# A change to a kernel

A Trainium2 kernel in raw Bass. Each change is traced through the code before it is run; then its result is given, and at the end why.

## The inputs

From the reference program:

~~~python
kernel_name = 'mk_conv_seq_d2_conv_nchw64_b81aa8'
~~~

The reference program's inputs, by name, type and shape:

~~~text
x: float32 [16, 64, 192, 192]
L0_conv_Ws: float32 [9, 64]
L0_conv_bs: float32 [9]
L0_conv_W1: float32 [12, 64]
L0_conv_b1: float32 [12]
L0_conv_W2: float32 [576, 12]
L0_conv_b2: float32 [576]
L0_conv_std_ch: float32 [576]
L0_conv_Wc: float32 [64, 64, 3, 3]
L0_conv_bc: float32 [64]
L1_conv_sw1: float32 [9, 64]
L1_conv_sb1: float32 [9]
L1_conv_sstd1: float32 [9]
L1_conv_cw1_1: float32 [12, 64]
L1_conv_cb1_1: float32 [12]
L1_conv_cw2_1: float32 [576, 12]
L1_conv_cb2_1: float32 [576]
L1_conv_cstd1: float32 [576]
L1_conv_sw2: float32 [9, 64]
L1_conv_sb2: float32 [9]
L1_conv_sstd2: float32 [9]
L1_conv_cw1_2: float32 [12, 64]
L1_conv_cb1_2: float32 [12]
L1_conv_cw2_2: float32 [576, 12]
L1_conv_cb2_2: float32 [576]
L1_conv_cstd2: float32 [576]
~~~

## The kernel

This version passes the check below. Parts that the changes do not touch are left out, as marked.

~~~python
from contextlib import ExitStack
import numpy as np
import concourse.bass as bass
from concourse import mybir
F32 = mybir.dt.float32
BF16 = mybir.dt.bfloat16
ALU = mybir.AluOpType
ACT = mybir.ActivationFunctionType
AX_X = mybir.AxisListType.X
ds = bass.ds
IMAGES, C, H, W = 16, 64, 192, 192
TAPS, MID = 9, 12
P = 128
HALVES = 2
HROWS = H // HALVES
PITCH = W + 1
IMG = (HROWS + 2) * PITCH + 2
ROWS = 4
TILE = ROWS * W
TILES = HROWS // ROWS
CHUNK = TILE // 2
PPITCH = 256
PARTS = 3
FILTERS = PARTS * HALVES * TAPS
DDFS = 3
PER_IMAGE = DDFS * TILES
PIECE = 2 * ROWS
PIECES = HROWS // PIECE
QUARTERS = 4
BORDERS = 4
SLOPE = 0.1
EPS = 1e-10
TINY = 2.0 ** -63
STD_SPATIAL = 1.4142135623730951 / 3
CF_STEPS = 5
PRIMED = 2
RESIDUAL = "residual"
ADDED = ((1, 2, 3, 4, 5, 6, 7), (1, 3, 4, 6, 7), (RESIDUAL, 1, 3, 4, 6, 7))
SLOTS = ({1: 2, 2: 3, 3: 4, 4: 5, 5: 6, 6: 7, 7: 8}, {1: 2, 3: 3, 4: 4, 6: 2, 7: 3, 5: 7, 8: 8})
TAP2_SLOTS = (5, 6)
ADDS = tuple(len(a) for a in ADDED)
SHARED = TILES - 2
PAIRS = H // 2
HPAIRS = PAIRS // 2
BLOCKS = 6
CONV_GROUPS = TILES
STORES = CONV_GROUPS + 1
HOME = STORES * 2 * 16
MEAN_PARTS = PIECES + 2 * CONV_GROUPS + 1
def ddf_stack_kernel(nc, x, wspatial_in, bspatial_in, w1_in, b1_in, w2_in, tabs_in, wconv_in, bconv_in,
                     ident_in, wvar_in, wcopy_in, masks_in, out):
    ctx = ExitStack()
    nc.disable_value_cache = True
    with ctx:
        def sb(name, shape, dt=F32):
            return ctx.enter_context(nc.sbuf_tensor(name, shape, dt))
        def pb(name, shape):
            return ctx.enter_context(nc.psum_tensor(name, shape, F32))
        def sem(name):
            return ctx.enter_context(nc.semaphore(name))
        img_a = sb("img_a", [P, IMG])
        img_b = sb("img_b", [P, IMG])
        prod = sb("prod", [P, 9, TILE])
        wcopy_f32 = prod[:, 0:2, :].rearrange("p a n -> p (a n)")[:, 0:TAPS * P]
        result = sb("result", [P, 2, TILE])
        conv_pairs = sb("conv_pairs", [P, HALVES, CHUNK])
        conv_rows = sb("conv_rows", [P, TILE])
        squares = sb("squares", [P, CHUNK])
        rstd = sb("rstd", [P, CHUNK])
        high = sb("high", [P, CHUNK], BF16)
        middle = sb("middle", [P, CHUNK], BF16)
        filters = sb("filters", [P, 2, CHUNK], BF16)
        wfilt = sb("wfilt", [P, DDFS, 2, P])
        wvar = sb("wvar", [P, P])
        ident = sb("ident", [P, P])
        wcopy = sb("wcopy", [P, TAPS, P], BF16)
        wconv = sb("wconv", [P, BLOCKS, P])
        bconv = sb("bconv", [P, 1])
        w1 = sb("w1", [P, DDFS, 32])
        b1 = sb("b1", [32 * DDFS, 1])
        w2 = sb("w2", [32 * DDFS, TAPS, C])
        tabs = sb("tabs", [P, 3, DDFS, TAPS])
        masks = sb("masks", [P, 4])
        wspatial = sb("wspatial", [P, DDFS, TAPS])
        wmean = sb("wmean", [P, DDFS])
        bspatial = sb("bspatial", [1, DDFS, TAPS])
        bmean = sb("bmean", [1, DDFS])
        brow = prod[0:1, 8, 0:DDFS * P].rearrange("p (d m) -> p d m", d=DDFS)
        bcol = sb("bcol", [P, DDFS])
        sums = sb("sums", [P, TILES])
        mean_parts = sb("mean_parts", [P, MEAN_PARTS])
        x_sums = mean_parts[:, 0:PIECES]
        pooled = sb("pooled", [P, 1])
        hidden = sb("hidden", [32 * DDFS, 1])
        cf_raw = sb("cf_raw", [P, TAPS])
        w2_mean = prod[0:32 * DDFS, 7, 0:C]
        b2_mean = sb("b2_mean", [P, DDFS])
        cf_sq = sb("cf_sq", [P, TAPS])
        cf_var = sb("cf_var", [P, 1])
        cf_std = sb("cf_std", [P, 1])
        cf_inv = sb("cf_inv", [P, 1])
        cf = sb("cf", [P, TAPS])
        spread = [pb(f"spread{i}", [P, ROWS * PPITCH]) for i in range(2)]
        acc = pb("acc", [P, ROWS * PPITCH])
        p_filt = pb("p_filt", [P, 512])
        p_var = pb("p_var", [P, 512])
        normed = p_var[:, 0:CHUNK]
        rest = normed
        p_hidden = spread[1][:, 0:1]
        p_cf = spread[1][:, 2 * PPITCH:2 * PPITCH + TAPS]
        consts_in = sem("consts_in")
        zeroed = sem("zeroed")
        prep = sem("prep")
        channel_prep = sem("channel_prep")
        bias_rows = sem("bias_rows")
        bias_psum = sem("bias_psum")
        weights_ready = sem("weights_ready")
        x_first = [sem(f"x_first{i}") for i in range(QUARTERS)]
        x_in = sem("x_in")
        x_summed = sem("x_summed")
        edge_zeroed = sem("edge_zeroed")
        paired = [sem(f"paired{i}") for i in range(2)]
        halo_a = sem("halo_a")
        halo_b = sem("halo_b")
        filt_ready = sem("filt_ready")
        squares_ready = sem("squares_ready")
        var_ready = sem("var_ready")
        inv_step = sem("inv_step")
        normed_ready = sem("normed_ready")
        high_ready = sem("high_ready")
        rest_ready = sem("rest_ready")
        middle_ready = sem("middle_ready")
        split_ready = sem("split_ready")
        spread_ready = sem("spread_ready")
        product_ready = sem("product_ready")
# ... lines 136 to 152 left out
        def added(im, ddf, i=0):
            return im * (TILES * sum(ADDS)) + (TILES * sum(ADDS[:ddf]) + PRIMED) + i * ADDS[ddf]
        def rows(img, r, count, dv):
            return img[:, ds(r * PITCH + dv, count * PITCH)].rearrange("p (r w) -> p r w", w=PITCH)[:, :, 0:W]
        def psum_rows(t, r=0, count=ROWS):
            return t[:, r * PPITCH:(r + count) * PPITCH].rearrange("p (r w) -> p r w", w=PPITCH)[:, :, 0:W]
        def flat(t):
            return t.rearrange("p (r w) -> p r w", w=W)
        def zero_borders(eng, img):
            last = (HROWS + 1) * PITCH
            for part in (img[:, 0:last + PITCH].rearrange("p (r w) -> p r w", w=PITCH)[:, :, 0:1],
                         img[:, last + PITCH:IMG], img[:, 1:PITCH], img[:, last + 1:last + PITCH]):
                eng.memset(part, 0.0).then_inc(zeroed, 1)
        def half_groups(k):
            return 2 * ({0: CONV_GROUPS - 2, CONV_GROUPS - 1: CONV_GROUPS - 1}.get(k, k - 1) if isinstance(k, int)
                        else k - 1)
        def stores(k):
            return {0: CONV_GROUPS - 2, CONV_GROUPS - 1: STORES - 1}.get(k, k - 1) if isinstance(k, int) else k - 1
        def started(i, first):
            return not isinstance(i, int) or i >= first
        def tiles(eng, step, peeled=2, opened=False):
            if not opened:
                step(0, 0, 0, edge=True)
            step(1, 0, 1, edge=True)
            if peeled == 4:
                step(2, 1, 0)
                step(3, 1, 1)
            for pair in range(peeled // 2, TILES // 2 - 1):
                step(2 * pair, pair, 0)
                step(2 * pair + 1, pair, 1)
            step(TILES - 2, TILES // 2 - 1, 0)
            step(TILES - 1, TILES // 2 - 1, 1, last=True)
# ... lines 185 to 187 left out
        def _(sp):
# ... lines 189 to 195 left out
            def load(image, start, count, signal):
                for half in range(HALVES):
                    above = 1 if isinstance(start, int) and start == 0 and half == 1 else 0
                    below = 1 if isinstance(start, int) and start + count == HROWS and half == 0 else 0
                    n = count + above + below
                    dst = img_a[half * C:(half + 1) * C, ds((start + 1 - above) * PITCH + 1, n * PITCH)]
                    sp.dma_start(dst.rearrange("p (r w) -> p r w", w=PITCH)[:, :, 0:W],
                                 x[ds(image, 1), :, ds(half * HROWS + start - above, n), :]
                                 .rearrange("b c r w -> (b c) r w")).then_inc(signal, 16)
            def image_body(im, more):
                base = im * PER_IMAGE
                def pair_rows(i, par):
                    sp.wait_ge(tile_done, base + i + 1 + PRIMED)
                    for half in range(HALVES):
                        tile = flat(result[half * C:(half + 1) * C, par, :])
                        for low in range(2):
                            slot = 2 * i + half * HPAIRS + low
                            dst = img_b[(1 - low) * C:(2 - low) * C, ds(slot * PITCH + 1, 2 * PITCH)]
                            sp.dma_start(dst.rearrange("p (r w) -> p r w", w=PITCH)[:, :, 0:W],
                                         tile[:, low::2, :]).then_inc(paired[par], 16)
                def unpair(k, half):
                    sp.wait_ge(conv_staged, im * (2 * CONV_GROUPS) + half_groups(k) + half + 1 + PRIMED)
                    for odd in range(2):
                        dst = flat(conv_rows[half * C:(half + 1) * C, :])[:, odd::2, :]
                        sp.dma_start(dst, flat(conv_pairs[odd * C:(odd + 1) * C, half, :]))\
                          .then_inc(conv_home[half], 16)
                def unpair_group_0():
                    for part in range(2):
                        sp.wait_ge(conv_staged, im * (2 * CONV_GROUPS) + half_groups(0) + part + 1 + PRIMED)
                        for half in range(HALVES):
                            for odd in range(2):
                                row = (2 if part == half else 0) + odd
                                sp.dma_start(conv_rows[half * C:(half + 1) * C, row * W:(row + 1) * W],
                                             conv_pairs[odd * C:(odd + 1) * C, part, half * W:(half + 1) * W])\
                                  .then_inc(conv_home[part], 16)
                def ddf1_step(i, pair, par, edge=False, last=False):
                    if started(i, 1):
                        pair_rows(i - 1, 1 - par)
                    if started(i, 3):
                        unpair(i - 2, 0)
                        unpair(i - 2, 1)
# ... lines 237 to 252 left out
                def store(i, par):
                    sp.wait_ge(tile_done, base + 2 * TILES + i + 1 + PRIMED)
                    for half in range(HALVES):
                        dst = out[ds(im, 1), :, ds(i * ROWS + half * HROWS, ROWS), :]
                        sp.dma_start(dst.rearrange("b c r w -> (b c) (r w)"),
                                     result[half * C:(half + 1) * C, par, :]).then_inc(stored[par], 16)
                def turn(piece):
                    if started(piece, 1):
                        store(2 * piece - 2, 0)
                        store(2 * piece - 1, 1)
                    if more:
                        sp.wait_ge(sum_step, added(im, 2, 2 * piece + 1) + 1)
                        if not isinstance(piece, int) or piece < SHARED // 2:
                            sp.wait_ge(residual_added, im * SHARED + 2 * piece + 2 + PRIMED)
                        sp.wait_ge(x_in, (im * PIECES + piece) * (HALVES * 16) + PRIMED)
                        load(im + 1, piece * PIECE, PIECE, x_in)
                turn(0)
                for piece in range(1, PIECES - 1):
                    turn(piece)
                turn(PIECES - 1)
                store(TILES - 2, 0)
                store(TILES - 1, 1)
# ... lines 275 to 283 left out
        def _(pool):
            zero_borders(nc.gpsimd, img_a)
            pool.wait_ge(weights_ready, 1)
            with pool.Fori(0, IMAGES) as im:
                for ddf in range(DDFS):
                    base = im * PER_IMAGE + ddf * TILES
                    def step(i, par, last=False, ddf=ddf, base=base):
                        total = prod[:, par, :]
                        for k, tap in enumerate(ADDED[ddf]):
                            if tap == RESIDUAL:
                                pool.wait_ge(product_ready, (base + i) * TAPS + 1 + PRIMED)
                                count = ROWS if last else ROWS // 2
                                nc.gpsimd.tensor_tensor(out=flat(total[:, 0:count * W]),
                                                        in0=flat(total[:, 0:count * W]),
                                                        in1=rows(img_a, i * ROWS + 1, count, 1),
                                                        op=ALU.add).then_inc(sum_step, 1)
                                continue
                            pool.wait_ge(product_ready, (base + i) * TAPS + tap + 1 + PRIMED)
                            if k:
                                pool.wait_ge(sum_step, added(im, ddf, i) + k)
                            nc.gpsimd.tensor_tensor(out=total, in0=total, in1=prod[:, SLOTS[ddf > 0][tap], :],
                                                    op=ALU.add).then_inc(sum_step, 1)
                    for pair in range(SHARED // 2):
                        step(2 * pair, 0)
                        step(2 * pair + 1, 1)
                    step(SHARED, 0, last=True)
                    step(SHARED + 1, 1, last=True)
        @block.scalar
        def _(act):
            nc.scalar.preload_act_table_set("natural_log_exp_and_others")
            act.wait_ge(weights_ready, 1)
            def invert(m, ddf):
                act.wait_ge(filt_ready, m + 1)
                nc.scalar.activation(squares[:], p_filt[:, 0:CHUNK], ACT.Square,
                                     bias=bcol[:, ddf:ddf + 1]).then_inc(squares_ready, 1)
                act.wait_ge(var_ready, m + 1)
                act.wait_ge(normed_ready, m + PRIMED)
                nc.scalar.activation(rstd[:], p_var[:, 0:CHUNK], ACT.Ln, bias=masks[:, 3:4]).then_inc(inv_step, 1)
                act.wait_ge(inv_step, 4 * m + 1)
                nc.scalar.activation(rstd[:], rstd[:], ACT.Exp, scale=0.5).then_inc(inv_step, 1)
                act.wait_ge(inv_step, 4 * m + 2)
                nc.scalar.activation(rstd[:], rstd[:], ACT.Ln, bias=masks[:, 2:3]).then_inc(inv_step, 1)
                act.wait_ge(inv_step, 4 * m + 3)
                nc.scalar.activation(rstd[:], rstd[:], ACT.Exp, scale=-1.0).then_inc(inv_step, 1)
            def round_parts(m):
                act.wait_ge(normed_ready, m + 1 + PRIMED)
                nc.scalar.activation(high[:], normed, ACT.Copy).then_inc(high_ready, 1)
                act.wait_ge(rest_ready, m + 1)
                nc.scalar.activation(middle[:], rest, ACT.Copy).then_inc(middle_ready, 1)
            def sum_x(piece):
                v = img_a[:, ds((piece * PIECE + 1) * PITCH + 1, PIECE * PITCH)]
                nc.scalar.activation(v, v, ACT.Copy, accum_out=x_sums[:, ds(piece, 1)]).then_inc(x_summed, 1)
            def channel_filters(im, ddf, meanwhile=lambda: None):
                q = slice(32 * ddf, 32 * ddf + 32)
                act.wait_ge(hidden_psum, im * DDFS + ddf + 1)
                nc.scalar.activation(hidden[q, :], p_hidden[q, :], ACT.Relu, bias=b1[q, :],
                                     scale=1.0 / (H * W)).then_inc(hidden_ready, 1)
                meanwhile()
                act.wait_ge(cf_step, (im * DDFS + ddf) * CF_STEPS + 2)
                nc.scalar.activation(cf_std[:], cf_var[:], ACT.Ln, bias=masks[:, 3:4],
                                     scale=1.0 / (TAPS - 1)).then_inc(cf_std_step, 1)
                act.wait_ge(cf_std_step, (im * DDFS + ddf) * 2 + 1)
                nc.scalar.activation(cf_std[:], cf_std[:], ACT.Exp, scale=0.5).then_inc(cf_std_step, 1)
            def stage(im, k, half):
                q = half_groups(k) + half
                act.wait_ge(conv_ready, im * (2 * CONV_GROUPS) + q + 1)
                if half == 0:
                    act.wait_ge(conv_stored, im * STORES + stores(k) + PRIMED)
                nc.scalar.activation(flat(conv_pairs[:, half, :]), psum_rows(acc, 2 * half, 2), ACT.Copy,
                                     accum_out=mean_parts[:, ds(PIECES + q, 1)]).then_inc(conv_staged, 1)
            def open_image(im, meanwhile=lambda: None):
                channel_filters(im, 0)
                invert(im * PER_IMAGE + 1, 0)
                meanwhile()
                round_parts(im * PER_IMAGE + 1)
            def image_body(im, more):
                for ddf in range(DDFS):
                    base = im * PER_IMAGE + ddf * TILES
# ... lines 362 to 367 left out
                    def finish(i, pair, par, ddf=ddf, base=base):
                        if ddf == 2:
                            act.wait_ge(stored[par], (im * (TILES // 2) + pair) * (HALVES * 16) + PRIMED)
                        act.wait_ge(acc_ready, im * (2 * TILES) + (ddf - 1) * TILES + i + 1)
                        if ddf == 1:
                            nc.scalar.activation(rows(img_b, i * ROWS + 1, ROWS, 1), psum_rows(acc), ACT.Relu,
                                                 accum_out=sums[:, ds(i, 1)]).then_inc(tile_done, 1)
                        else:
                            nc.scalar.activation(flat(result[:, par, :]), psum_rows(acc),
                                                 ACT.Copy).then_inc(tile_done, 1)
                    def step(i, pair, par, edge=False, last=False, ddf=ddf, base=base, finish=finish):
                        if ddf and not edge:
                            finish(i - 2, pair - 1, par)
                        follows = (ddf if not last else (None, 2, 0 if more else None)[ddf])
                        if follows is not None:
                            invert(base + i + 1, follows)
                        if ddf == 0 and started(i, 3):
                            stage(im, i - 2, 0)
                        if follows is not None:
                            round_parts(base + i + 1)
                        if ddf == 2 and more and par == 1 and started(i, 3):
                            act.wait_ge(x_in, (im * PIECES + pair) * (HALVES * 16) + PRIMED)
                            sum_x(pair - 1)
                        if ddf == 0 and started(i, 3):
                            stage(im, i - 2, 1)
                        if ddf == 2 and more and last:
                            act.wait_ge(x_in, (im + 1) * (PIECES * HALVES * 16) + PRIMED)
                            sum_x(PIECES - 1)
                    tiles(act, step, 2 if ddf else 4, opened=(ddf == 0))
                    if ddf == 0:
                        for k in (CONV_GROUPS - 2, 0):
                            for half in range(HALVES):
                                stage(im, k, half)
                        stage(im, CONV_GROUPS - 1, 0)
                    else:
                        finish(TILES - 2, TILES // 2 - 1, 0)
                        if ddf == 2 and more:
                            open_image(im + 1, lambda finish=finish: finish(TILES - 1, TILES // 2 - 1, 1))
                        else:
                            finish(TILES - 1, TILES // 2 - 1, 1)
            for piece in range(PIECES):
                if piece % (PIECES // QUARTERS) == 0:
                    act.wait_ge(x_first[piece * QUARTERS // PIECES], HALVES * 16)
                sum_x(piece)
            invert(0, 0)
# ... lines 413 to 418 left out
        def _(dve):
# ... lines 420 to 422 left out
            dve.wait_ge(consts_in, 12 * 16)
            nc.vector.tensor_reduce(wmean[:], wspatial[:], AX_X, ALU.add).then_inc(prep, 1)
            nc.vector.tensor_reduce(bmean[:], bspatial[:], AX_X, ALU.add).then_inc(prep, 1)
            dve.wait_ge(prep, 4)
            nc.vector.tensor_scalar(wmean[:], wmean[:], -1.0 / TAPS, None, ALU.mult).then_inc(prep, 1)
            nc.vector.tensor_scalar(bmean[:], bmean[:], -1.0 / TAPS, None, ALU.mult).then_inc(prep, 1)
            dve.wait_ge(prep, 6)
            for d in range(DDFS):
                nc.vector.tensor_scalar(wspatial[:, d, :], wspatial[:, d, :], wmean[:, d:d + 1], None,
                                        ALU.add).then_inc(prep, 1)
                nc.vector.tensor_scalar(bspatial[:, d, :], bspatial[:, d, :], bmean[:, d:d + 1], None,
                                        ALU.add).then_inc(prep, 1)
            dve.wait_ge(prep, 6 + 2 * DDFS)
            for d in range(DDFS):
# ... lines 437 to 445 left out
            nc.vector.tensor_copy(wcopy[:].rearrange("p a n -> p (a n)"), wcopy_f32).then_inc(prep, 1)
            nc.vector.tensor_tensor(out=tabs[:, 1], in0=tabs[:, 1], in1=tabs[:, 2], op=ALU.mult).then_inc(prep, 1)
            dve.wait_ge(bias_psum, 1)
            nc.vector.tensor_copy(bcol[:], p_filt[:, 0:DDFS]).then_inc(prep, 1)
            nc.vector.tensor_reduce(w2_mean, w2[:].rearrange("q t c -> q c t"), AX_X, ALU.add).then_inc(channel_prep, 1)
            nc.vector.tensor_reduce(b2_mean[:], tabs[:, 0], AX_X, ALU.add).then_inc(channel_prep, 1)
            dve.wait_ge(channel_prep, 2)
            nc.vector.tensor_scalar(w2_mean, w2_mean, -1.0 / TAPS, None, ALU.mult).then_inc(channel_prep, 1)
            nc.vector.tensor_scalar(b2_mean[:], b2_mean[:], -1.0 / TAPS, None, ALU.mult).then_inc(channel_prep, 1)
            dve.wait_ge(channel_prep, 4)
            for tap in range(TAPS):
                nc.vector.tensor_tensor(out=w2[:, tap, :], in0=w2[:, tap, :], in1=w2_mean,
                                        op=ALU.add).then_inc(channel_prep, 1)
            for d in range(DDFS):
                nc.vector.tensor_scalar(tabs[:, 0, d, :], tabs[:, 0, d, :], b2_mean[:, d:d + 1], None,
                                        ALU.add).then_inc(channel_prep, 1)
            dve.wait_ge(channel_prep, 4 + TAPS + DDFS)
            nc.vector.tensor_scalar(mean_parts[:, MEAN_PARTS - 1:], bconv[:], float(H * W // 2), None,
                                    ALU.mult).then_inc(prep, 1)
            dve.wait_ge(prep, 6 + 2 * DDFS + DDFS * 2 * PARTS * HALVES + 4)
            nc.vector.memset(sums[:], 0.0).then_inc(weights_ready, 1)
            dve.wait_ge(weights_ready, 1)
            def normalise(m, ddf):
                dve.wait_ge(inv_step, 4 * m + 4)
                nc.vector.scalar_tensor_tensor(out=normed, in0=p_filt[:, 0:CHUNK], scalar=bcol[:, ddf:ddf + 1],
                                               in1=rstd[:], op0=ALU.add, op1=ALU.mult).then_inc(normed_ready, 1)
            def take_high(m):
                dve.wait_ge(high_ready, m + 1)
                nc.vector.scalar_tensor_tensor(out=rest, in0=high[:], scalar=masks[:, 0:1], in1=normed,
                                               op0=ALU.mult, op1=ALU.add).then_inc(rest_ready, 1)
            def take_middle(m, par):
                dve.wait_ge(middle_ready, m + 1)
                nc.vector.scalar_tensor_tensor(out=filters[:, par, :], in0=middle[:], scalar=masks[:, 1:2],
                                               in1=rest, op0=ALU.mult, op1=ALU.add).then_inc(split_ready, 1)
            def mean(im, ddf):
                done, count = ((x_summed, im * PIECES + PIECES),
                               (conv_staged, (im + 1) * (2 * CONV_GROUPS) + PRIMED),
                               (tile_done, im * PER_IMAGE + 2 * TILES + PRIMED))[ddf]
                dve.wait_ge(done, count)
                nc.vector.tensor_reduce(pooled[:], (x_sums, mean_parts[:], sums[:])[ddf],
                                        AX_X, ALU.add).then_inc(pooled_ready, 1)
            def channel_filters(im, ddf):
                at = (im * DDFS + ddf) * CF_STEPS
                dve.wait_ge(cf_psum, im * DDFS + ddf + 1)
                nc.vector.tensor_tensor(out=cf_raw[:], in0=p_cf, in1=tabs[:, 0, ddf, :],
                                        op=ALU.add).then_inc(cf_step, 1)
                dve.wait_ge(cf_step, at + 1)
                nc.vector.scalar_tensor_tensor(out=cf_sq[:], in0=cf_raw[:], scalar=1.0, in1=cf_raw[:], op0=ALU.mult,
                                               op1=ALU.mult, accum_out=cf_var[:]).then_inc(cf_step, 1)
                dve.wait_ge(cf_std_step, (im * DDFS + ddf) * 2 + 2)
                nc.vector.tensor_scalar(cf_std[:], cf_std[:], EPS, None, ALU.add).then_inc(cf_step, 1)
                dve.wait_ge(cf_step, at + 3)
                nc.vector.reciprocal(cf_inv[:], cf_std[:]).then_inc(cf_step, 1)
                dve.wait_ge(cf_step, at + 4)
                nc.vector.scalar_tensor_tensor(out=cf[:], in0=cf_raw[:], scalar=cf_inv[:, 0:1],
                                               in1=tabs[:, 1, ddf, :], op0=ALU.mult,
                                               op1=ALU.mult).then_inc(cf_step, 1)
                dve.wait_ge(cf_step, at + 5)
            def image_body(im, more):
                def total(i, par):
                    dve.wait_ge(sum_step, added(im, 0, i) + ADDS[0])
                    nc.vector.tensor_tensor(out=result[:, par, :], in0=prod[:, par, :], in1=result[:, par, :],
                                            op=ALU.add).then_inc(total_ready, 1)
                def leaky(i, par):
                    dve.wait_ge(total_ready, im * TILES + i + 1)
                    nc.vector.scalar_tensor_tensor(out=result[:, par, :], in0=result[:, par, :],
                                                   scalar=SLOPE, in1=result[:, par, :], op0=ALU.mult,
                                                   op1=ALU.max).then_inc(tile_done, 1)
                def conv_store(k, r, at=0, count=ROWS):
                    homes = stores(k) + (2 if isinstance(k, int) and k == 0 else 1)
                    for half in range(HALVES):
                        dve.wait_ge(conv_home[half], im * HOME + homes * 32 + PRIMED)
                    nc.vector.scalar_tensor_tensor(out=rows(img_a, r + 1, count, 1),
                                                   in0=flat(conv_rows[:, at * W:(at + count) * W]),
                                                   scalar=bconv[:, 0:1], in1=rows(img_a, r + 1, count, 1),
                                                   op0=ALU.add, op1=ALU.add).then_inc(conv_stored, 1)
                for ddf in range(DDFS):
                    base = im * PER_IMAGE + ddf * TILES
                    if ddf == 0:
                        nc.vector.memset(img_b[C:P, PAIRS * PITCH + 1:PAIRS * PITCH + 1 + W], 0.0)\
                          .then_inc(edge_zeroed, 1)
                    else:
                        if ddf == 1:
                            normalise(base, ddf)
# ... lines 530 to 536 left out
                        dve.wait_ge((halo_a, halo_b)[ddf - 1], im * 32 + 32)
                    def step(i, pair, par, edge=False, last=False, ddf=ddf, base=base):
                        n = base + i
                        first = edge and par == 0
                        for tap in range(TAPS):
                            if tap == 0:
# ... lines 543 to 545 left out
                            elif tap == 8 and ddf == 0:
                                dst = result[:, par, :]
                            else:
                                dst = prod[:, SLOTS[ddf > 0][tap], :]
                            if ddf == 0 and 1 <= tap <= 7 and not first:
# ... lines 551 to 562 left out
                            nc.vector.scalar_tensor_tensor(
                                out=flat(dst), in0=rows(source[ddf], i * ROWS + tap // 3, ROWS, tap % 3),
                                scalar=cf[:, tap:tap + 1], in1=psum_rows(spread[(par + tap) % 2]),
                                op0=ALU.mult, op1=ALU.mult).then_inc(product_ready, 1)
                            if ddf == 2 and tap == 7 and not (isinstance(i, int) and i >= SHARED):
                                dve.wait_ge(product_ready, n * TAPS + 6 + PRIMED)
                                row = prod[:, SLOTS[1][5], (ROWS - 1) * W:]
                                nc.vector.tensor_tensor(out=flat(row), in0=flat(row),
                                                        in1=rows(img_a, i * ROWS + ROWS, 1, 1),
                                                        op=ALU.add).then_inc(row_added, 1)
                            if ddf == 0 and not first:
                                if tap == 1:
# ... lines 575 to 580 left out
                            if follows is not None:
# ... lines 582 to 585 left out
                                if tap == 6:
                                    take_middle(n + 1, 1 - par)
                    tiles(dve, step, 2 if ddf else 4)
                    if ddf == 0:
                        dve.wait_ge(product_ready, (base + TILES) * TAPS + PRIMED)
# ... lines 591 to 595 left out
                        conv_store(0, HROWS - 2, 2, 2)
                    if ddf == 2 and more:
                        mean(im + 1, 0)
                        channel_filters(im + 1, 0)
# ... lines 600 to 608 left out
        def _(pe):
            pe.wait_ge(bias_rows, DDFS * 2 * PARTS * HALVES)
            for d in range(DDFS):
                mm = nc.tensor.matmul(p_filt[:, d:d + 1], lhsT=brow[:, d, :], rhs=ident[0:1, 0:1], start=True, stop=True)
            mm.then_inc(bias_psum, 1)
            pe.wait_ge(weights_ready, 1)
            def filt(m, i, ddf):
                pe.wait_ge(normed_ready, m + PRIMED)
                for chunk in range(2):
                    q = slice(chunk * P // 2, (chunk + 1) * P // 2)
                    mm = nc.tensor.matmul(flat(p_filt[q, 0:CHUNK]), lhsT=wfilt[:, ddf, chunk, q],
                                          rhs=rows(source[ddf], i * ROWS + 2 * chunk + 1, 2, 1),
                                          start=True, stop=True)
                mm.then_inc(filt_ready, 1)
            def variance(m):
                pe.wait_ge(squares_ready, m + 1)
                nc.tensor.matmul(p_var[:, 0:CHUNK], lhsT=wvar[:], rhs=squares[:], start=True,
                                 stop=True).then_inc(var_ready, 1)
            def add(slot, chunk, start=False, stop=False):
                return nc.tensor.matmul(psum_rows(acc, 2 * chunk, 2), lhsT=ident[:],
                                        rhs=flat(prod[:, slot, chunk * CHUNK:(chunk + 1) * CHUNK]),
                                        start=start, stop=stop)
            def spread_filter(n, par, tap, first, ddf_of_all):
                first = first and tap < 2
                pe.wait_ge(product_ready, n * TAPS + (0 if first else tap - 1) + PRIMED)
                if first and tap == 1:
                    pe.wait_ge(cf_step, ddf_of_all * CF_STEPS + 1)
                for chunk in range(2):
                    c = slice(chunk * P // 2, (chunk + 1) * P // 2)
                    mm = nc.tensor.matmul(psum_rows(spread[(par + tap) % 2], 2 * chunk, 2),
                                          lhsT=wcopy[c, tap, :], rhs=flat(filters[c, par, :]),
                                          start=True, stop=True)
                mm.then_inc(spread_ready, 1)
            def open_image(im, meanwhile=lambda tap: None):
                channel_filters(im, 0)
                n = im * PER_IMAGE
                pe.wait_ge(split_ready, n + 1)
                for tap in range(TAPS):
                    spread_filter(n, 0, tap, True, im * DDFS)
                    if tap == 0:
                        filt(n + 1, 1, 0)
                    if tap == 2:
                        variance(n + 1)
                    meanwhile(tap)
                    if tap == TAPS - 1:
                        filt(n + 2, 2, 0)
            def channel_filters(im, ddf):
                q = slice(32 * ddf, 32 * ddf + 32)
                pe.wait_ge(pooled_ready, im * DDFS + ddf + 1)
                nc.tensor.matmul(p_hidden[q, :], lhsT=w1[:, ddf, :], rhs=pooled[:], start=True,
                                 stop=True).then_inc(hidden_psum, 1)
                pe.wait_ge(hidden_ready, im * DDFS + ddf + 1)
                for half in range(HALVES):
                    for tap in range(TAPS):
                        mm = nc.tensor.matmul(p_cf[half * C:(half + 1) * C, tap:tap + 1], lhsT=w2[q, tap, :],
                                              rhs=hidden[q, :], start=True, stop=True)
                mm.then_inc(cf_psum, 1)
            def convolve(slot, count, out_ap, blocks=range(BLOCKS)):
                for block in blocks:
                    mm = nc.tensor.matmul(out_ap, lhsT=wconv[:, block, :],
                                          rhs=rows(img_b, slot + block // 3, count, block % 3),
                                          start=(block == 0), stop=(block == BLOCKS - 1))
                return mm
            def image_body(im, more):
                def group(k, half, blocks=range(BLOCKS)):
                    if blocks[0] == 0:
                        pe.wait_ge(conv_staged, im * (2 * CONV_GROUPS) + half_groups(k) + half - 1 + PRIMED)
                    mm = convolve(2 * k - 1 + half * HPAIRS, 2, psum_rows(acc, 2 * half, 2), blocks)
                    if blocks[-1] == BLOCKS - 1:
                        mm.then_inc(conv_ready, 1)
                for ddf in range(DDFS):
# ... lines 680 to 682 left out
                    def accumulate(i, par, tap, ddf=ddf, base=base):
                        if tap == 1:
                            pe.wait_ge(tile_done, base + i + PRIMED)
                            add(SLOTS[1][5], 0, start=True)
                        if tap == 3:
                            if ddf == 2 and not (isinstance(i, int) and i >= SHARED):
                                pe.wait_ge(row_added, im * SHARED + i + 1)
                            add(SLOTS[1][5], 1, start=True)
                        if tap == 4:
                            add(SLOTS[1][8], 0)
                            add(SLOTS[1][8], 1)
                        if tap == 5:
                            add(TAP2_SLOTS[par], 0)
                            add(TAP2_SLOTS[par], 1)
                        if tap == 6:
                            if ddf == 2 and not (isinstance(i, int) and i >= SHARED):
                                nc.tensor.matmul(psum_rows(acc, 2, 1), lhsT=ident[:],
                                                 rhs=rows(img_a, i * ROWS + 3, 1, 1), start=False,
                                                 stop=False).then_inc(residual_added, 1)
                            pe.wait_ge(sum_step, added(im, ddf, i) + ADDS[ddf])
                            add(par, 0, stop=True)
                        if tap == 7:
                            add(par, 1, stop=True).then_inc(acc_ready, 1)
                    def step(i, pair, par, edge=False, last=False, ddf=ddf, base=base,
                             accumulate=accumulate, group=group):
                        n = base + i
                        first = edge and par == 0
                        last_but_one = isinstance(i, int) and i == TILES - 2
                        pe.wait_ge(split_ready, n + 1)
                        for tap in range(TAPS):
                            spread_filter(n, par, tap, edge and par == 0, im * DDFS + ddf)
                            follows = (ddf if not last else (None, 2, 0 if more else None)[ddf])
                            if follows is not None:
                                if tap == 0 and first:
                                    filt(n + 1, 0 if last else i + 1, follows)
                                if tap == 2:
                                    variance(n + 1)
                            after = (None if last else ddf if not last_but_one else (None, 2, 0 if more else None)[ddf])
                            if tap == TAPS - 1 and last_but_one and ddf == 2 and more:
                                pe.wait_ge(x_summed, (im + 1) * PIECES + 1)
                            if tap == TAPS - 1 and after is not None:
                                filt(n + 2, 0 if last_but_one else i + 2, after)
                            if ddf and not (edge and par == 0):
                                accumulate(i - 1, 1 - par, tap)
                            if ddf == 0 and 1 <= tap < 7 and started(i, 3):
                                half, blocks = ((0, (1, 2)), (0, (3,)), (0, (4, 5)),
                                                (1, (0, 1)), (1, (2, 3)), (1, (4, 5)))[tap - 1]
                                group(i - 2, half, blocks)
                            if ddf == 0 and tap == 7 and started(i, 2):
                                for p, count in ((par, pair), (1 - par, pair if par == 0 else pair + 1)):
                                    pe.wait_ge(paired[p], (im * (TILES // 2) + count) * (2 * HALVES * 16) + PRIMED)
                                group(i - 1, 0, (0,))
                            if ddf == 0 and tap == 8 and last:
                                group(i - 1, 0, (1, 2))
                    tiles(pe, step, 2 if ddf else 4, opened=(ddf == 0))
                    if ddf == 0:
                        group(CONV_GROUPS - 2, 0, (3, 4, 5))
                        group(CONV_GROUPS - 2, 1)
                        pe.wait_ge(paired[1], (im + 1) * (TILES // 2 * 2 * HALVES * 16) + PRIMED)
                        before = im * (2 * CONV_GROUPS) + half_groups(0) - 1
                        pe.wait_ge(conv_staged, before + PRIMED)
                        convolve(HPAIRS - 1, 2, psum_rows(acc, 0, 2)).then_inc(conv_ready, 1)
                        pe.wait_ge(conv_staged, before + 1 + PRIMED)
                        pe.wait_ge(edge_zeroed, im + 1)
                        convolve(0, 1, psum_rows(acc, 2, 1))
                        convolve(PAIRS - 1, 1, psum_rows(acc, 3, 1)).then_inc(conv_ready, 1)
                        group(CONV_GROUPS - 1, 0)
                        group(CONV_GROUPS - 1, 1, (0, 1, 2, 3))
                        pe.wait_ge(conv_stored, im * STORES + stores(CONV_GROUPS - 1) + PRIMED)
                        filt(base + TILES, 0, 1)
                        group(CONV_GROUPS - 1, 1, (4,))
                        variance(base + TILES)
                        group(CONV_GROUPS - 1, 1, (5,))
                    if ddf == 2 and more:
                        def last_sum(tap, accumulate=accumulate, base=base):
                            if tap == 1:
                                pe.wait_ge(product_ready, (base + TILES) * TAPS + PRIMED)
                            for turn in ((), (1, 3), (4,), (5,), (6,), (7,), (), (), ())[tap]:
                                accumulate(TILES - 1, 1, turn)
                        open_image(im + 1, last_sum)
                    elif ddf:
                        pe.wait_ge(product_ready, (base + TILES) * TAPS + PRIMED)
                        for tap in range(TAPS):
                            accumulate(TILES - 1, 1, tap)
            pe.wait_ge(x_summed, 1)
            filt(0, 0, 0)
            variance(0)
            open_image(0)
            with pe.Fori(0, IMAGES - 1) as im:
                image_body(im, True)
            image_body(IMAGES - 1, False)
def kernel(x, L0_conv_Ws, L0_conv_bs, L0_conv_W1, L0_conv_b1, L0_conv_W2, L0_conv_b2, L0_conv_std_ch,
# ... lines 775 to 819 left out
    masks = np.zeros((P, 4), f32)
# ... lines 821 to 836 left out
    args = [nc.dram_tensor(f"in_{k}", v.shape, mybir.dt.from_np(v.dtype), kind="ExternalInput").ap()
            for k, v in arrays.items()]
    res = nc.dram_tensor("result_dram", (IMAGES, C, H, W), F32, kind="ExternalOutput").ap()
# ... lines 840 to 843 left out
~~~

## The check

Each version is built for the chip and then run in the instruction-level simulator with its race detector on. The run must end, and the outputs must be finite and agree with the reference within bounds. A version can fail by a data race, a semaphore race, a deadlock, NaN or inf, wrong values, a read of memory that it has not written, or a refusal by the build. The simulator fills memory that was never written with NaN and refuses most reads of bytes that still belong to an earlier tile. The race detector takes semaphore waits and drains, with what follows from them, as order. Queue order serves between TensorE's matmuls and transposes, except in the row-tile case below; on another engine it does not order a compute instruction's write after an earlier compute instruction's read, whatever the distance. It also counts as data races, when nothing orders them, two engines on one PSUM bank and 32-partition quadrant, reads included; two matmuls from different row tiles of one tiling mode into one bank and quadrant; and two Pool instructions in which different Q7 cores both read or both write the same 16 partitions, the cores being counted from each operand's start partition. A wait on an engine's compute instruction covers its earlier compute instructions. Most reads of SBUF or PSUM bytes last written under another tensor's name are refused, padding included.

## Change 1, to the kernel above

~~~diff
--- before.py
+++ after.py
@@ -67,7 +67,9 @@
         conv_rows = sb("conv_rows", [P, TILE])
         squares = sb("squares", [P, CHUNK])
         rstd = sb("rstd", [P, CHUNK])
+        normed = sb("normed", [P, CHUNK])
         high = sb("high", [P, CHUNK], BF16)
+        rest = squares
         middle = sb("middle", [P, CHUNK], BF16)
         filters = sb("filters", [P, 2, CHUNK], BF16)
         wfilt = sb("wfilt", [P, DDFS, 2, P])
@@ -104,8 +106,6 @@
         acc = pb("acc", [P, ROWS * PPITCH])
         p_filt = pb("p_filt", [P, 512])
         p_var = pb("p_var", [P, 512])
-        normed = p_var[:, 0:CHUNK]
-        rest = normed
         p_hidden = spread[1][:, 0:1]
         p_cf = spread[1][:, 2 * PPITCH:2 * PPITCH + TAPS]
         consts_in = sem("consts_in")
@@ -327,9 +327,9 @@
                 nc.scalar.activation(rstd[:], rstd[:], ACT.Exp, scale=-1.0).then_inc(inv_step, 1)
             def round_parts(m):
                 act.wait_ge(normed_ready, m + 1 + PRIMED)
-                nc.scalar.activation(high[:], normed, ACT.Copy).then_inc(high_ready, 1)
+                nc.scalar.activation(high[:], normed[:], ACT.Copy).then_inc(high_ready, 1)
                 act.wait_ge(rest_ready, m + 1)
-                nc.scalar.activation(middle[:], rest, ACT.Copy).then_inc(middle_ready, 1)
+                nc.scalar.activation(middle[:], rest[:], ACT.Copy).then_inc(middle_ready, 1)
             def sum_x(piece):
                 v = img_a[:, ds((piece * PIECE + 1) * PITCH + 1, PIECE * PITCH)]
                 nc.scalar.activation(v, v, ACT.Copy, accum_out=x_sums[:, ds(piece, 1)]).then_inc(x_summed, 1)
@@ -467,16 +467,16 @@
             dve.wait_ge(weights_ready, 1)
             def normalise(m, ddf):
                 dve.wait_ge(inv_step, 4 * m + 4)
-                nc.vector.scalar_tensor_tensor(out=normed, in0=p_filt[:, 0:CHUNK], scalar=bcol[:, ddf:ddf + 1],
+                nc.vector.scalar_tensor_tensor(out=normed[:], in0=p_filt[:, 0:CHUNK], scalar=bcol[:, ddf:ddf + 1],
                                                in1=rstd[:], op0=ALU.add, op1=ALU.mult).then_inc(normed_ready, 1)
             def take_high(m):
                 dve.wait_ge(high_ready, m + 1)
-                nc.vector.scalar_tensor_tensor(out=rest, in0=high[:], scalar=masks[:, 0:1], in1=normed,
+                nc.vector.scalar_tensor_tensor(out=rest[:], in0=high[:], scalar=masks[:, 0:1], in1=normed[:],
                                                op0=ALU.mult, op1=ALU.add).then_inc(rest_ready, 1)
             def take_middle(m, par):
                 dve.wait_ge(middle_ready, m + 1)
                 nc.vector.scalar_tensor_tensor(out=filters[:, par, :], in0=middle[:], scalar=masks[:, 1:2],
-                                               in1=rest, op0=ALU.mult, op1=ALU.add).then_inc(split_ready, 1)
+                                               in1=rest[:], op0=ALU.mult, op1=ALU.add).then_inc(split_ready, 1)
             def mean(im, ddf):
                 done, count = ((x_summed, im * PIECES + PIECES),
                                (conv_staged, (im + 1) * (2 * CONV_GROUPS) + PRIMED),
@@ -650,8 +650,6 @@
                     if tap == 2:
                         variance(n + 1)
                     meanwhile(tap)
-                    if tap == TAPS - 1:
-                        filt(n + 2, 2, 0)
             def channel_filters(im, ddf):
                 q = slice(32 * ddf, 32 * ddf + 32)
                 pe.wait_ge(pooled_ready, im * DDFS + ddf + 1)
@@ -707,21 +705,17 @@
                              accumulate=accumulate, group=group):
                         n = base + i
                         first = edge and par == 0
-                        last_but_one = isinstance(i, int) and i == TILES - 2
                         pe.wait_ge(split_ready, n + 1)
                         for tap in range(TAPS):
                             spread_filter(n, par, tap, edge and par == 0, im * DDFS + ddf)
                             follows = (ddf if not last else (None, 2, 0 if more else None)[ddf])
                             if follows is not None:
-                                if tap == 0 and first:
+                                if tap == 0:
+                                    if last and ddf == 2:
+                                        pe.wait_ge(x_summed, (im + 1) * PIECES + 1)
                                     filt(n + 1, 0 if last else i + 1, follows)
                                 if tap == 2:
                                     variance(n + 1)
-                            after = (None if last else ddf if not last_but_one else (None, 2, 0 if more else None)[ddf])
-                            if tap == TAPS - 1 and last_but_one and ddf == 2 and more:
-                                pe.wait_ge(x_summed, (im + 1) * PIECES + 1)
-                            if tap == TAPS - 1 and after is not None:
-                                filt(n + 2, 0 if last_but_one else i + 2, after)
                             if ddf and not (edge and par == 0):
                                 accumulate(i - 1, 1 - par, tap)
                             if ddf == 0 and 1 <= tap < 7 and started(i, 3):
~~~

### Trace

1. Hunks in order.
- `normed` becomes an SBUF tensor [P, 384] fp32 and `rest` becomes another name for `squares`.
- The two PSUM aliases on `p_var` go.
- `round_parts` reads `normed[:]` and `rest[:]`.
- `normalise`, `take_high` and `take_middle` use the SBUF operands.
- `open_image` on PE loses `filt(n + 2, 2, 0)`.
- PE `step` runs `filt(n + 1, ...)` at tap 0 of every step whose `follows` is not None, with the `x_summed` wait for the last ddf 2 step, and loses the tap 8 `filt(n + 2, ...)` and its wait.

2. SBUF space, in bytes per partition. IMG = 98*193+2 = 18916 floats, so the two images take 151328. Adding:
- `prod` 27648 gives 178976, `result` 6144 gives 185120, `conv_pairs` and `conv_rows` 6144 give 191264.
- `squares` and `rstd` 3072 give 194336; `high`, `middle`, `filters` 3072 give 197408.
- `wfilt` 3072, `wvar` and `ident` 1024, `wcopy` 2304, `wconv` 3072 give 206880.
- `bconv`, `w1`, `b1`, `w2` 2696 give 209576; `tabs`, `masks` 340 give 209916.
- `wspatial`, `wmean`, `bspatial`, `bmean`, `bcol` 252 give 210168; `sums` and `mean_parts` 676 give 210844.
- The remaining small tensors, 140, give 210984.

The new `normed` adds 1536: 212520. The SBUF page of the Trainium skill gives about 208 KiB usable, so about 472 bytes remain unpadded. Rounding each tensor up to 32 bytes would add about 504 and overshoot slightly; the printed code does not show such rounding for raw tensors. This stays an open risk, not a finding.

3. Operand legality. `scalar_tensor_tensor` in `take_high` now has bf16 `high` and fp32 `normed` in SBUF, both starting at partition 0, as does the pointer scalar. `normalise` has one PSUM tensor (`p_filt`) and SBUF `rstd`. All are legal, and no two inputs start in different quadrants.

4. Does every m still get exactly one `filt`, in order? m=0 is explicit before `open_image(0)`. `open_image` gives m=1 at tap 0. `step(1, ...)` has n=1 and gives m=2 with i+1=2; a middle step i=20 gives m=21. The last ddf 0 step has `follows` None, and `filt(base + TILES, 0, 1)` gives m=48. Step 0 of ddf 1 gives 49; its last step, n=95, gives m=96 with tile 0 and ddf 2. Last ddf 2 step, n=143, gives m=144, tile 0, ddf 0 when `more`. In the last image `follows` is None. The sequence is complete, and each `variance(m)` at tap 2 comes after its `filt`.

5. Can ACT `Square` for m+1 overwrite `squares` while DVE `take_middle(m)` still reads `rest`? `Square` waits `filt_ready, (m+1)+1`. That increment belongs to `filt(m+1)`, now issued on PE behind `pe.wait_ge(split_ready, n + 1)` with n=m. `split_ready` m+1 is the completion of `take_middle(m)`. For m=0 this is the wait in `open_image`; for m=20 it opens step 20; for m=47 PE passed it in the last step before `filt(base + TILES, 0, 1)`. The removed tap 8 `filt` would have preceded that wait, so its move closes exactly this hazard.

6. The same chain covers ACT's own read. `middle` Copy(m) reads `rest`; `take_middle(m)` waits `middle_ready, m + 1`, so `Square(m+1)` is also behind that read, and `middle` itself is free for Copy(m+1).

7. Does `take_high(m)` write `squares` while PE `variance(m)` reads it? It waits `high_ready, m + 1`; ACT issued that copy after `act.wait_ge(var_ready, m + 1)` in `invert`. The matmul is finished. The writer `Square(m)` is an earlier ACT instruction, covered too.

8. `take_high(m)` reads `normed`, then `normalise(m+1)` writes it on the same DVE queue, which alone does not order them. `normalise(m+1)` waits `inv_step, 4*(m+1)+4`; those ACT instructions follow `filt_ready` m+2, which follows `split_ready` m+1 and hence all DVE work through `take_middle(m)`. The ACT read for `high` is covered through `high_ready`. Write before read: `high` Copy(m) waits `normed_ready, m + 1 + PRIMED`, and `take_high` inherits that. `middle` Copy waits `rest_ready`; `take_middle` inherits it.

9. PSUM bank of `p_var`. Writers are PE variance only, and its reader is `Ln(m)`. `variance(m+1)` waits `squares_ready, m + 2`, an ACT increment later than `Ln(m)`, and covering it. The bank has no DVE user now. `p_filt` is rewritten after `normed_ready, m + PRIMED`, so after `normalise(m-1)` and, through `inv_step`, after `Square(m-1)`.

10. Does the later `filt` read what it should? In the ddf 2 last step, n=143, it reads the next image's `img_a` tile 0. It waits `x_summed, (im + 1) * PIECES + 1`, which is `sum_x(0)` of the next image, issued by ACT at i=3. In the last ddf 1 step, tile 0 of the next source was finished at ACT step 2, and PE's `tile_done` waits of earlier `accumulate` calls cover it. In ddf 0 the move is from just before one `spread_filter` to just after it, while `group(i - 2, ...)` and its stores work on tiles behind. The `conv_store` placement and `source` are in lines left out; DVE learns of `filt(t)` through `inv_step` before it can process tile t.

11. Deadlock. PE tap 0 of step n needs `normed_ready, n + 1 + PRIMED`, which `split_ready` n+1 already implies. ACT `invert(n+1)` needs that `filt`, then `variance` at tap 2. `variance` waits only for `Square`. DVE's `normalise` at a later tap needs nothing of PE beyond tap 2, except `spread_ready` supplied in order. ACT's `stage(i - 2, 0)` comes after `invert`, and its group ends at tap 3, after the variance. `filt` adds no backward edge. The exact DVE taps of `normalise` and `take_high` are in lines left out.

12. Weighing. The riskiest new access is ACT `Square` writing `squares` while it doubles as `rest`; `pe.wait_ge(split_ready, n + 1)` before the relocated `filt` closes it. The only remaining doubt is the narrow SBUF margin of about 472 bytes. The forecast is a pass.

Verdict before the run: it passes the check (chance of passing: 83 in 100).

### Result

The version passed the check. It also gave the right result on a Trainium2 chip.

## Why change 1 passed

A near version failed with a data race:

~~~text
RaceCondition: Single-core race (core 0)
WRITE(squares) without proper synchronization with prior op READ(squares) which is DVE instruction #129, but this WRITE is only synchronized with DVE instructions through #128.
[cut]
~~~

From that version to this one:

~~~diff
--- before.py
+++ after.py
@@ -651,6 +651,4 @@
                         variance(n + 1)
                     meanwhile(tap)
-                    if tap == TAPS - 1:
-                        filt(n + 2, 2, 0)
             def channel_filters(im, ddf):
                 q = slice(32 * ddf, 32 * ddf + 32)
@@ -708,5 +706,4 @@
                         n = base + i
                         first = edge and par == 0
-                        last_but_one = isinstance(i, int) and i == TILES - 2
                         pe.wait_ge(split_ready, n + 1)
                         for tap in range(TAPS):
@@ -714,13 +711,10 @@
                             follows = (ddf if not last else (None, 2, 0 if more else None)[ddf])
                             if follows is not None:
-                                if tap == 0 and first:
+                                if tap == 0:
+                                    if last and ddf == 2:
+                                        pe.wait_ge(x_summed, (im + 1) * PIECES + 1)
                                     filt(n + 1, 0 if last else i + 1, follows)
                                 if tap == 2:
                                     variance(n + 1)
-                            after = (None if last else ddf if not last_but_one else (None, 2, 0 if more else None)[ddf])
-                            if tap == TAPS - 1 and last_but_one and ddf == 2 and more:
-                                pe.wait_ge(x_summed, (im + 1) * PIECES + 1)
-                            if tap == TAPS - 1 and after is not None:
-                                filt(n + 2, 0 if last_but_one else i + 2, after)
                             if ddf and not (edge and par == 0):
                                 accumulate(i - 1, 1 - par, tap)
~~~

`rest = squares` puts DVE's read in `take_middle` on the bytes that ACT's `Square` rewrites. The rule, from the check text, is that a write needs semaphore order after another engine's earlier read.

`Square(m)` waits only for `filt_ready, m + 1`, so in a middle step its order against `take_middle(m - 1)` must come from what PE held before `filt(m)`; ACT's own earlier wait on `rest_ready` reaches only `take_high(m - 1)`. Here `filt(n + 1, ...)` at tap 0 follows `pe.wait_ge(split_ready, n + 1)`. That count is reached when `take_middle(n)` completes. In `open_image` the same wait precedes `filt(n + 1, 1, 0)`, and the last ddf 0 step passes it before `filt(base + TILES, 0, 1)`.

The near version issued `filt(n + 2, ...)` at tap 8 of step n. PE then held `split_ready` n+1 and, from `spread_filter`, `product_ready` at `n * TAPS + 7 + PRIMED`, the product of tap 6. DVE issues `take_middle(n + 1, 1 - par)` right after that product. This fits the message's "only synchronized with DVE instructions through #128" and the read by #129. In the printed code `take_middle` is the only DVE instruction that reads `squares`, so #129 is a `take_middle`; the message does not say what #128 is.

In the original kernel the early `filt` was safe for these bytes, because `rest` lay in `p_var` and `squares` was read only by PE's `variance`. `Square(m)` followed that read through `var_ready`.

The trace in hindsight. The forecast was right; step 5 decided it, with the real hazard and the closing wait.

With `HROWS` 96 and `ROWS` 4, `TILES` is 24. Step 2's "`sums` and `mean_parts` 676" is 96 + 244 = 340, so the total is 212184, not "212520", leaving about 600 bytes, not "472". Its 32-byte rounding "about 504" is 488, the two images' 16 bytes each included, so the total would be 212672 and not "overshoot slightly".

Step 4's "gives m=48", "gives 49", "n=95, gives m=96" and "n=143, gives m=144" should be 24, 25, n=47 with m=48, and n=71 with m=72. Step 5's "m=47" is 23; step 10's "n=143" is 71.

Step 10 rested partly on left-out `source` and `conv_store` lines; step 11 on left-out DVE taps. The pass settles the space doubt.

To carry over. When a scratch tensor takes on a second reader on another engine, check that the chain leading to its next overwrite contains a wait on that reader's completion, especially where a producer is issued one tile ahead.
